# A change to a kernel

A Trainium2 kernel in raw Bass. Each change is traced through the code before it is run; then its result is given, and at the end why.

## The inputs

The reference program's inputs, by name, type and shape:

~~~text
x: float32 [2, 256, 64, 64]
L0_conv_w_qkv: float32 [768, 256]
L0_conv_w_proj: float32 [256, 256]
L1_conv_g_w: float32 [256, 256]
L1_conv_g_b: float32 [256]
L1_conv_theta_w: float32 [64, 64]
L1_conv_theta_b: float32 [64]
L1_conv_phi_w: float32 [64, 192]
L1_conv_phi_b: float32 [64]
L1_conv_W_w: float32 [256, 256]
L1_conv_W_b: float32 [256]
L1_conv_bn_gamma: float32 [256]
L1_conv_bn_beta: float32 [256]
L1_conv_bn_mean: float32 [256]
L1_conv_bn_var: float32 [256]
~~~

## The kernel

This version passes the check below. Parts that the changes do not touch are left out, as marked.

~~~python
from contextlib import ExitStack
import concourse.bass as bass
from concourse import mybir
ALU = mybir.AluOpType
ACT = mybir.ActivationFunctionType
AX = mybir.AxisListType
F32 = mybir.dt.float32
F16 = mybir.dt.float16
BF16 = mybir.dt.bfloat16
I32 = mybir.dt.int32
B, C, H, W = 2, 256, 64, 64
N = H * W
CT = C // 128
HEADS, D = 8, 32
G = 4
NG = HEADS // G
CH = 512
NC = N // CH
JT = N // 128
CM = C // 4
M = N // 4
MT = M // 128
LP = G * CH // 128
EPS = 1e-5
QS = 16.0
MW = 1024.0
MW1 = 256.0
SCORE1 = 1.0 / (QS * QS)
PS = 1024.0
WS = 256.0
YS = 1.0 / (QS * WS)
# ... lines 32 to 43 stand in the diff
    return 1 if k <= 2 else 2 if k <= 4 else k - 2
# ... lines 45 to 63 stand in the diff
    with ExitStack() as root:
        used = {}
        def unique(name):
            used[name] = used.get(name, 0) + 1
            return name if used[name] == 1 else f"{name}_{used[name]}"
        def sb(ctx, name, shape, dt=F32):
            return ctx.enter_context(nc.sbuf_tensor(unique(name), shape, dt))
        def sem(ctx, name):
            return ctx.enter_context(nc.semaphore(unique(name)))
        scores6 = root.enter_context(nc.psum_tensor("scores6", [128, 6 * CH], F32))
        bank = [scores6[:, i * 3 * CH:(i + 1) * 3 * CH] for i in range(2)]
        buf = [scores6[:, i * 2 * CH:(i + 1) * 2 * CH] for i in range(NBUF)]
        psOL = root.enter_context(nc.psum_tensor("psOL", [128, 2 * CH], F32))
        psO, psL = psOL[:, 0:CH], psOL[:, CH:2 * CH]
        def slot(i):
            return scores6[:, (i % 6) * CH:(i % 6 + 1) * CH]
        wq_sb = sb(root, "wq_sb", [128, CT, 3 * C])
        wp_sb = sb(root, "wp_sb", [128, CT, C])
        cw = [sb(root, f"cw_{n}", [128, CT, CM + CM + C], F16) for n in ("hi", "lo")]
        col = sb(root, "col", [128, CT, 8])
        tb_sb = sb(root, "tb_sb", [CM, 2])
        sA = sb(root, "sA", [128, CT, 4])
        epsc = sb(root, "epsc", [128, 1])
        ident = sb(root, "ident", [128, 128])
        ones = sb(root, "ones", [128, D])
        X = sb(root, "X", [128, CT, N])
        O = sb(root, "O", [128, CT, N])
        heads = sb(root, "heads", [128, 128], BF16)
        safe = sb(root, "safe", [1, 1], I32)
        L = sb(root, "L", [128, CH])
        Ls = sb(root, "Ls", [128, NG, NC, LP])
        def end_phase(ctx, sems):
            with nc.Block() as block:
                @block.gpsimd
                def _(pool):
                    for s in sems[0::5]:
                        pool.sem_clear(s)
                @block.vector
                def _(dve):
                    for s in sems[1::5]:
                        dve.sem_clear(s)
                @block.scalar
                def _(act):
                    for s in sems[2::5]:
                        act.sem_clear(s)
                @block.tensor
                def _(pe):
                    for s in sems[3::5]:
                        pe.sem_clear(s)
                @block.sync
                def _(sp):
                    for s in sems[4::5]:
                        sp.sem_clear(s)
        with ExitStack() as ctx:
# ... lines 118 to 123 left out
            s_sq = sem(ctx, "s_sq")
# ... lines 125 to 133 left out
            with nc.Block() as block:
                @block.sync
                def _(sp):
                    for dst, src in loads:
                        sp.dma_start(dst, src).then_inc(s_w, 16)
                    sp.wait_ge(s_zero, 2)
                    for dst, src in small:
                        sp.dma_start(dst, src).then_inc(s_w, 16)
                    sp.wait_ge(s_w, 16 * (len(loads) + len(small)))
                @block.gpsimd
                def _(pool):
                    nc.gpsimd.memset(ident[:], 0.0).then_inc(s_id, 1)
                    pool.wait_ge(s_id, 1)
                    nc.gpsimd.affine_select(out=ident[:], in_=ident[:], compare_op=ALU.not_equal, fill=1.0,
                                            base=0, pattern=[[-1, 128]], channel_multiplier=1).then_inc(s_id, 1)
                    pool.wait_ge(s_id, 2)
                @block.vector
                def _(dve):
# ... lines 152 to 156 left out
                    for h in range(G):
                        last = nc.vector.memset(heads[h * D:(h + 1) * D, h * D:(h + 1) * D], 1.0)
# ... lines 159 to 167 left out
                    nc.vector.reciprocal(sA[:, :, 1], sA[:, :, 0]).then_inc(s_bn, 1)
                    dve.wait_ge(s_sq, 1)
                    nc.vector.tensor_tensor(sA[:, :, 1], sA[:, :, 0], col[:, :, 2], ALU.mult).then_inc(s_bn, 1)
                    nc.vector.tensor_tensor(col[:, :, 6], col[:, :, 1], col[:, :, 4], ALU.subtract).then_inc(s_bn, 1)
                    dve.wait_ge(s_bn, 4)
                    nc.vector.tensor_tensor(col[:, :, 7], col[:, :, 6], sA[:, :, 1], ALU.mult).then_inc(s_bn, 1)
                    dve.wait_ge(s_bn, 5)
                    nc.vector.tensor_tensor(sA[:, :, 2], col[:, :, 7], col[:, :, 3], ALU.add).then_inc(s_bn, 1)
                    nc.vector.tensor_scalar(sA[:, :, 3], sA[:, :, 1], 1.0 / (PS * QS), None, ALU.mult).then_inc(s_bn, 1)
                    dve.wait_ge(s_bn, 7)
                @block.scalar
                def _(act):
                    act.wait_ge(s_w, 16 * (len(loads) + len(small)))
                    nc.scalar.activation(cw[0][:], cw32[:], ACT.Copy, scale=WS).then_inc(s_cw, 1)
                    act.wait_ge(s_bn, 2)
                    nc.scalar.activation(sA[:, :, 0], sA[:, :, 1], ACT.Sqrt).then_inc(s_sq, 1)
# ... lines 184 to 201 stand in the diff
                        s_st = sem(c2, "s_st")
                        s_sq = sem(c2, "s_sqr")
                        s_nm = sem(c2, "s_nm")
                        s_nx = sem(c2, "s_nx")
# ... lines 206 to 212 stand in the diff
                            def _(pe):
                                def norms(u):
                                    pe.wait_ge(s_sq, u + 1)
                                    if u >= 2:
                                        pe.wait_ge(s_nx, u - 1)
                                    nc.tensor.matmul((psO, psL)[u % 2], heads[:], sq[u % 2][:], start=True, stop=True
                                                     ).then_inc(s_nm, 1)
                                for u in range(NU):
                                    k, c = divmod(u, NC)
                                    if u >= 6:
                                        pe.wait_ge(s_ev, u - 5)
                                    if g == 0 and k == 0:
                                        pe.wait_ge(s_x[c], 16)
                                    for t in range(CT):
                                        w = wq_sb[:, t, k * C + g * 128:k * C + (g + 1) * 128]
                                        last = nc.tensor.matmul(slot(u), w, X[:, t, c * CH:(c + 1) * CH],
# ... lines 229 to 232 left out
                                for q in range(JT // 4):
                                    if q >= 6:
                                        pe.wait_ge(s_ve, q - 5)
                                    else:
                                        pe.wait_ge(s_ev, NU + q - 5)
                                    for r in range(4):
                                        j = 4 * q + r
                                        for t in range(CT):
                                            last = nc.tensor.matmul(
                                                slot(NU + q)[:, r * 128:(r + 1) * 128], X[:, t, j * 128:(j + 1) * 128],
                                                wq_sb[:, t, 2 * C + g * 128:2 * C + (g + 1) * 128],
                                                start=(t == 0), stop=(t == CT - 1))
                                    last.then_inc(s_vm, 1)
                                    if q < 2:
                                        norms(NU - 2 + q)
                                    if q == 3:
                                        pe.wait_ge(s_b, 2)
                                        nc.tensor.transpose(psO[0:1, 0:128], bound[:, 2:3], ident[:, :]).then_inc(s_nm, 1)
                            @block.scalar
# ... lines 252 to 265 stand in the diff
                                    nc.scalar.copy(V[:, 4 * q:4 * q + 4, :].rearrange("p j n -> p (j n)"), slot(NU + q)
                                                   ).then_inc(s_ve, 1)
                            @block.vector
                            def _(dve):
                                def largest(u):
                                    dve.wait_ge(s_nm, u + 1)
# ... lines 272 to 281 stand in the diff
                                largest(NU - 2)
                                largest(NU - 1)
                                dve.wait_ge(s_nx, NU)
                                nc.vector.tensor_reduce(bound[:, 0:2], nmax[:].rearrange("p (k c) -> p k c", k=2),
                                                        AX.X, ALU.max).then_inc(s_b, 1)
                                dve.wait_ge(s_b, 1)
                                nc.vector.tensor_tensor(bound[:, 2:3], bound[:, 0:1], bound[:, 1:2], ALU.mult
                                                        ).then_inc(s_b, 1)
                                dve.wait_ge(s_nm, NU + 1)
                                nc.vector.tensor_reduce(bound[0:1, 3:4], psO[0:1, 0:128], AX.X, ALU.max).then_inc(s_b, 1)
                                dve.wait_ge(s_b, 3)
                                nc.vector.tensor_scalar(safe[:], bound[0:1, 3:4], (LIMIT / SCORE) ** 2, None, ALU.is_le
                                                        ).then_inc(s_b, 1)
                                for q in range(0, JT // 4, 2):
                                    dve.wait_ge(s_vm, q + 1)
                                    if q:
                                        dve.wait_ge(s_ve, q)
# ... lines 299 to 389 stand in the diff
                        s_ready = sem(c2, "s_ready")
                        s_exp = sem(c2, "s_exp")
                        s_pv = sem(c2, "s_pv")
                        s_add = sem(c2, "s_add")
                        s_sum = sem(c2, "s_sum")
                        s_o_free = sem(c2, "s_o_free")
                        s_l_free = sem(c2, "s_l_free")
                        s_out = sem(c2, "s_out")
                        s_inv = sem(c2, "s_inv")
                        s_r = sem(c2, "s_ri")
# ... lines 400 to 416 stand in the diff
                                        last = nc.tensor.matmul(psO[h * D:(h + 1) * D, :],
                                                                V[:, j, h * D:(h + 1) * D],
# ... lines 419 to 508 stand in the diff
                                            dve.wait_ge(s_add, (c + 1) * ADDS + n - (sum_of(n) != sum_of(n - 1)))
                                            old = acc[:, sum_of(n)]
                                        nc.vector.tensor_tensor(acc[:, sum_of(n)], old, new, ALU.add).then_inc(s_add, 1)
                                        if n == ADDS // 2 and not first:
                                            dve.wait_ge(s_out, 16 * (c + 1))
                                            nc.vector.reciprocal(Ls[:, g, bass.ds(c - 1, 1), :],
                                                                 Ls[:, g, bass.ds(c - 1, 1), :]).then_inc(s_inv, 1)
                                chunk(0, True)
                                with dve.Fori(1, NC) as c:
# ... lines 518 to 532 stand in the diff
                s_ww = sem(ctx, "s_ww")
                Yh = sb(ctx, "Yh", [128, CT, N], F16)
                Yl = sb(ctx, "Yl", [128, CT, N], F16)
                s_yh = sem(ctx, "s_yh")
                s_yl = sem(ctx, "s_yl")
                s_rec = sem(ctx, "s_rec")
                s_mm = sem(ctx, "s_mm1")
                s_ev = sem(ctx, "s_ev1")
                with ExitStack() as c2:
                    R = sb(c2, "R", [128, CT, N])
# ... lines 543 to 545 left out
                    with nc.Block() as block:
                        @block.sync
                        def _(sp):
                            def spread(c):
                                cs = slice(c * CH, (c + 1) * CH)
# ... lines 551 to 567 left out
                        def _(dve):
                            def normalise(c):
                                cs = slice(c * CH, (c + 1) * CH)
# ... lines 571 to 573 left out
                            def low(u):
                                c, t = divmod(u, CT)
                                cs = slice(c * CH, (c + 1) * CH)
# ... lines 577 to 583 left out
                            for u in range(NC * CT):
# ... lines 585 to 587 left out
                                cs = slice(c * CH, (c + 1) * CH)
# ... lines 589 to 596 left out
                        def _(act):
                            for u in range(NC * CT):
                                c, t = divmod(u, CT)
                                act.wait_ge(s_ev, u + 1)
                                nc.scalar.activation(Yh[:, t, c * CH:(c + 1) * CH], X[:, t, c * CH:(c + 1) * CH],
                                                     ACT.Copy, scale=QS).then_inc(s_yh, 1)
# ... lines 603 to 616 left out
                TB = sb(ctx, "TB", [128, N], F16)
                PA = sb(ctx, "PA", [128, M], F16)
                PB = sb(ctx, "PB", [128, M], F16)
# ... lines 620 to 622 left out
                with ExitStack() as c2:
# ... lines 624 to 632 left out
                    UN = 4
                    with nc.Block() as block:
                        @block.gpsimd
                        def _(pool):
                            nc.gpsimd.memset(TB[CM:128, :].bitcast(F32), 0.0).then_inc(s_pad, 1)
                            nc.gpsimd.memset(PB[CM:128, :].bitcast(F32), 0.0).then_inc(s_pad, 1)
                            pool.wait_ge(s_pad, 2)
                            nc.gpsimd.memset(PB[CM:CM + 1, :], MW1).then_inc(s_pad, 1)
                            pool.wait_ge(s_pad, 3)
# ... lines 642 to 710 left out
                        def _(sp):
                            sp.wait_ge(s_hi, NC)
                            sp.dma_start(TB[0:CM, :], TA[0:CM, :]).then_inc(s_cp, 16)
                            sp.wait_ge(s_hi, NC + 1)
                            sp.dma_start(PA[CM:128, :], PA[0:CM, :]).then_inc(s_cp, 16)
                            sp.wait_ge(s_cp, 32)
# ... lines 717 to 756 left out
                        def _(pool):
                            for i in range(JT):
                                pool.wait_ge(s_mx, i + 1)
                                nc.gpsimd.tensor_scalar(m16[:, i:i + 1], mx[:, i:i + 1], -SCORE1, None, ALU.mult
                                                        ).then_inc(s_m16, 1)
                                pool.wait_ge(s_m16, i + 1)
                                nc.gpsimd.tensor_copy(stat[:, 0, i:i + 1], m16[:, i:i + 1]).then_inc(s_mb, 1)
# ... lines 764 to 780 left out
                            def scores(c, p, k):
                                o = NE * p + k
                                for r in range(SZ[k]):
                                    m = slice((3 * k + r) * 128, (3 * k + r + 1) * 128)
                                    dst = bank[o % 2][:, r * CH:(r + 1) * CH]
                                    nc.tensor.matmul(dst, PA[:, m], TA[:, bass.ds(c * CH, CH)], start=True, stop=False)
                                    last = nc.tensor.matmul(dst, PB[:, m], TB[:, bass.ds(c * CH, CH)],
                                                            start=False, stop=True)
                                last.then_inc(s_s, 1)
# ... lines 790 to 944 left out
~~~

## The check

Each version is built for the chip and then run in the instruction-level simulator with its race detector on. The run must end, and the outputs must be finite and agree with the reference within bounds. A version can fail by a data race, a semaphore race, a deadlock, NaN or inf, wrong values, a read of memory that it has not written, or a refusal by the build. The simulator fills memory that was never written with NaN and refuses most reads of bytes that still belong to an earlier tile.

## Change 1, to the kernel above

~~~diff
--- before.py
+++ after.py
@@ -32,12 +32,9 @@
 LIMIT = 60.0
 SCORE = 1.0 / (QS * QS * float(D) ** 0.5)
 RING = 4
-SIZES = ([2, 2] * 15 + [2, 1, 1]) * 2
 NBUF = 3
-NOPS = len(SIZES)
-UNITS = JT * G
-STARTS = [sum(SIZES[:o]) for o in range(NOPS)]
-SUM_PE = [9, 20, 31]
+LAG = 2
+SUM_PE = [7, 15, 23, 31]
 SUM_V = [j for j in range(JT) if j not in SUM_PE]
 def adds_through(j):
     k = sum(1 for t in SUM_V if t <= j)
@@ -45,19 +42,11 @@
 ADDS = adds_through(JT - 1)
 def sum_of(n):
     return n % 2 if n < 2 else (n + ADDS) % 2
-DONE_BY = [next(o for o in range(NOPS) if STARTS[o] + SIZES[o] >= G * (j + 1)) for j in range(JT)]
-VALUES_AT = [d + 1 for d in DONE_BY]
-SUMS_AT = [DONE_BY[j] + 2 for j in SUM_PE]
-ACC_AT = [NOPS + 1, NOPS + 3]
-O_AT, L_AT = 3, 8
-WORK = [(at, "values", j) for j, at in enumerate(VALUES_AT)]
-WORK += [(at, "sums", j) for j, at in zip(SUM_PE, SUMS_AT)]
-WORK += [(at, "acc", k) for k, at in enumerate(ACC_AT)]
-TAIL = max(at for at, _, _ in WORK) + 1 - NOPS
-ORDER = sorted((w for w in WORK if w[1] != "values"), key=lambda w: w[0])
-FIRST_SUM, LAST_SUM = ORDER[0][1:], ORDER[-1][1:]
-assert all(at >= DONE_BY[j] for at, what, j in WORK if what != "acc") and FIRST_SUM[0] == "sums"
-assert NOPS % NBUF == 0 and sum(SIZES) == UNITS and SUM_V[:4] == [0, 1, 2, 3]
+NSUM = len(SUM_PE) + 2
+ACC_AFTER = [JT + 1, JT + 2]
+O_AT, L_AT = 3, 9
+TERMS = [(0, 0), (0, 1), (1, 0)]
+assert SUM_V[:4] == [0, 1, 2, 3] and JT % RING == 0
 def conv_seq(nc, x, wqkv, wproj, gw, tw, pw, ww, vectors, biases, out, r_dram, r1_dram):
     x_v = x.rearrange("b (t p) n -> b p t n", p=128)
     out_v = out.rearrange("b (t p) n -> b p t n", p=128)
@@ -184,18 +173,16 @@
             end_phase(ctx, [s_cw, s_w, s_zero, s_id, s_sq, s_bn, s_hd])
         def layer0(b):
             with ExitStack() as ctx:
-                Qst = sb(ctx, "Qst", [128, G, N], F16)
-                Kst = sb(ctx, "Kst", [128, G, N], F16)
+                Q = sb(ctx, "Q", [128, 2, N], F16)
+                K = sb(ctx, "K", [128, 2, N], F16)
                 V = sb(ctx, "V", [128, JT, G * D])
+                QK = (Q, K)
                 s_x = [sem(ctx, f"s_x{c}") for c in range(NC)]
-                s_pad = sem(ctx, "s_pad")
                 s_mm = sem(ctx, "s_mm")
                 s_ev = sem(ctx, "s_ev")
                 s_hi = sem(ctx, "s_hi")
                 for g in range(NG):
                     with ExitStack() as c2:
-                        hi = [sb(c2, f"hi{k}", [128, N], F16) for k in range(2)]
-                        lo = [sb(c2, f"lo{k}", [128, N], F16) for k in range(2)]
                         sq = [sb(c2, f"sq{k}", [128, CH], BF16) for k in range(2)]
                         nmax = sb(c2, "nmax", [128, 2 * NC])
                         bound = sb(c2, "bound", [128, 4])
@@ -206,7 +193,6 @@
                         s_vm = sem(c2, "s_vm")
                         s_ve = sem(c2, "s_ve")
                         s_b = sem(c2, "s_b")
-                        s_z = sem(c2, "s_z")
                         NU = 2 * NC
                         with nc.Block() as block:
                             @block.tensor
@@ -252,14 +238,13 @@
                             def _(act):
                                 for u in range(NU):
                                     k, c = divmod(u, NC)
+                                    cs = slice(c * CH, (c + 1) * CH)
                                     act.wait_ge(s_mm, u + 1)
-                                    nc.scalar.activation(hi[k][:, c * CH:(c + 1) * CH], slot(u), ACT.Copy,
-                                                         scale=QS).then_inc(s_hi, 1)
+                                    nc.scalar.activation(QK[k][:, 0, cs], slot(u), ACT.Copy, scale=QS).then_inc(s_hi, 1)
                                     if u >= 2:
                                         act.wait_ge(s_nm, u - 1)
                                     act.wait_ge(s_hi, u + 1)
-                                    nc.scalar.activation(sq[u % 2][:], hi[k][:, c * CH:(c + 1) * CH], ACT.Square
-                                                         ).then_inc(s_sq, 1)
+                                    nc.scalar.activation(sq[u % 2][:], QK[k][:, 0, cs], ACT.Square).then_inc(s_sq, 1)
                                 for q in range(1, JT // 4, 2):
                                     act.wait_ge(s_vm, q + 1)
                                     act.wait_ge(s_ve, q)
@@ -272,10 +257,10 @@
                                     nc.vector.tensor_reduce(nmax[:, u:u + 1], (psO, psL)[u % 2], AX.X, ALU.max).then_inc(s_nx, 1)
                                 for u in range(NU):
                                     k, c = divmod(u, NC)
+                                    cs = slice(c * CH, (c + 1) * CH)
                                     dve.wait_ge(s_hi, u + 1)
                                     nc.vector.scalar_tensor_tensor(
-                                        out=lo[k][:, c * CH:(c + 1) * CH], in0=slot(u), scalar=QS,
-                                        in1=hi[k][:, c * CH:(c + 1) * CH],
+                                        out=QK[k][:, 1, cs], in0=slot(u), scalar=QS, in1=QK[k][:, 0, cs],
                                         op0=ALU.mult, op1=ALU.subtract).then_inc(s_ev, 1)
                                     if u >= 2:
                                         largest(u - 2)
@@ -299,91 +284,16 @@
                                     nc.vector.tensor_copy(V[:, 4 * q:4 * q + 4, :].rearrange("p j n -> p (j n)"), slot(NU + q)
                                                           ).then_inc(s_ve, 1)
                                 dve.wait_ge(s_b, 4)
-                            @block.gpsimd
-                            def _(pool):
-                                if g:
-                                    nc.gpsimd.memset(Qst[96:97, :, :], 0.0).then_inc(s_z, 1)
-                                else:
-                                    nc.gpsimd.memset(Qst[96:128, :, :].bitcast(F32), 0.0).then_inc(s_z, 1)
-                                    nc.gpsimd.memset(Kst[96:128, :, :].bitcast(F32), 0.0).then_inc(s_pad, 1)
-                                    pool.wait_ge(s_pad, 1)
-                                    nc.gpsimd.memset(Kst[96:97, :, :], MW).then_inc(s_pad, 1)
-                                    pool.wait_ge(s_pad, 2)
-                                pool.wait_ge(s_z, 1)
                             @block.sync
                             def _(sp):
                                 if g == 0:
                                     for c in range(NC):
                                         sp.dma_start(X[:, :, c * CH:(c + 1) * CH], x_v[b, :, :, c * CH:(c + 1) * CH]
                                                      ).then_inc(s_x[c], 16)
-                                n = 0
                                 if g:
                                     sp.dma_start(Ls[:, g - 1, NC - 1, :], L[0:128:D, :]).then_inc(s_st, 16)
-                                    n += 16
-                                for k, dst, parts in ((0, Qst, (hi[0], lo[0], hi[0])), (1, Kst, (hi[1], hi[1], lo[1]))):
-                                    sp.wait_ge(s_ev, NC * (k + 1))
-                                    for h in range(G):
-                                        for r, part in enumerate(parts):
-                                            sp.dma_start(dst[r * D:(r + 1) * D, h, :],
-                                                         part[h * D:(h + 1) * D, :]).then_inc(s_st, 16)
-                                            n += 16
-                                sp.wait_ge(s_st, n)
-                        end_phase(c2, s_x + [s_pad, s_mm, s_ev, s_hi, s_st, s_sq, s_nm, s_nx, s_vm, s_ve, s_b, s_z])
-                    known_safe = nc.values_load(safe[0:1, 0:1], min_val=0, max_val=1)
-                    with ExitStack() as c2, nc.If(known_safe < 1):
-                        mp = sb(c2, "mp", [128, G, JT, 3])
-                        mcol = sb(c2, "mcol", [128, G * JT])
-                        mrow = sb(c2, "mrow", [128, 128], F16)
-                        s_s = sem(c2, "s_s")
-                        s_m = sem(c2, "s_m")
-                        s_t = sem(c2, "s_t")
-                        s_r = sem(c2, "s_r")
-                        parts = [(0, 3), (3, 6), (6, 8)]
-                        n_it = G * len(parts)
-                        with nc.Block() as block:
-                            @block.gpsimd
-                            def _(pool):
-                                pool.sem_inc(s_m, 2)
-                            @block.tensor
-                            def _(pe):
-                                with pe.Fori(0, JT) as it:
-                                    for h in range(G):
-                                        for k, (c0, c1) in enumerate(parts):
-                                            o = h * 3 + k
-                                            pe.wait_ge(s_m, it * n_it + o + 1)
-                                            for c in range(c0, c1):
-                                                last = nc.tensor.matmul(
-                                                    bank[o % 2][:, (c - c0) * CH:(c - c0 + 1) * CH],
-                                                    Qst[0:96, h, bass.ds(it * 128, 128)],
-                                                    Kst[0:96, h, c * CH:(c + 1) * CH], start=True, stop=True)
-                                            last.then_inc(s_s, 1)
-                                pe.wait_ge(s_t, 1)
-                                nc.tensor.transpose(psL[:, 0:128], mcol[:, :], ident[:, :]).then_inc(s_s, 1)
-                            @block.vector
-                            def _(dve):
-                                with dve.Fori(0, JT) as it:
-                                    for h in range(G):
-                                        for k, (c0, c1) in enumerate(parts):
-                                            o = h * 3 + k
-                                            dve.wait_ge(s_s, it * n_it + o + 1)
-                                            nc.vector.tensor_reduce(
-                                                mp[:, h, bass.ds(it, 1), k], bank[o % 2][:, 0:(c1 - c0) * CH],
-                                                AX.X, ALU.max).then_inc(s_m, 1)
-                                dve.wait_ge(s_m, 2 + JT * n_it)
-                                nc.vector.tensor_reduce(mcol[:, :], mp[:].rearrange("p h i k -> p (h i) k"),
-                                                        AX.X, ALU.max).then_inc(s_t, 1)
-                                dve.wait_ge(s_t, 1)
-                            @block.scalar
-                            def _(act):
-                                act.wait_ge(s_s, JT * n_it + 1)
-                                nc.scalar.mul(mrow[:, :], psL[:, 0:128], -1.0 / MW).then_inc(s_t, 1)
-                            @block.sync
-                            def _(sp):
-                                sp.wait_ge(s_t, 2)
-                                for h in range(G):
-                                    sp.dma_start(Qst[96:97, h, :], mrow[h * JT:(h + 1) * JT, :]).then_inc(s_r, 16)
-                                sp.wait_ge(s_r, 16 * G)
-                        end_phase(c2, [s_s, s_m, s_t, s_r])
+                                    sp.wait_ge(s_st, 16)
+                        end_phase(c2, s_x + [s_mm, s_ev, s_hi, s_st, s_sq, s_nm, s_nx, s_vm, s_ve, s_b])
                     with ExitStack() as c2:
                         P = sb(c2, "P", [128, RING * G, CH])
                         acc = sb(c2, "acc", [128, 2, G, CH])
@@ -400,17 +310,19 @@
                         with nc.Block() as block:
                             @block.tensor
                             def _(pe):
-                                def scores(before, o, c):
-                                    if before is not None:
-                                        pe.wait_ge(s_exp, before)
-                                    for k in range(SIZES[o]):
-                                        j, h = divmod(STARTS[o] + k, G)
-                                        last = nc.tensor.matmul(buf[o % NBUF][:, k * CH:(k + 1) * CH],
-                                                                Kst[:, h, j * 128:(j + 1) * 128],
-                                                                Qst[:, h, bass.ds(c * CH, CH)], start=True, stop=True)
+                                def scores(c, j):
+                                    cs = slice(c * CH, (c + 1) * CH)
+                                    for n, (kp, qp) in enumerate(TERMS):
+                                        for h in range(G):
+                                            rows = slice(h * D, (h + 1) * D)
+                                            dst = buf[(2 * (c * JT + j) + h // 2) % NBUF]
+                                            last = nc.tensor.matmul(dst[:, (h % 2) * CH:(h % 2 + 1) * CH],
+                                                                    K[rows, kp, j * 128:(j + 1) * 128],
+                                                                    Q[rows, qp, cs], start=(n == 0), stop=(n == 2))
                                     last.then_inc(s_ready, 1)
-                                def values(c, j):
-                                    pe.wait_ge(s_exp, c * NOPS + DONE_BY[j] + 1)
+                                def values(c, j, waits):
+                                    if waits:
+                                        pe.wait_ge(s_exp, c * 2 * JT + 2 * j + 2)
                                     if j == 0:
                                         pe.wait_ge(s_o_free, c + 1)
                                     for h in range(G):
@@ -419,90 +331,83 @@
                                                                 P[:, (j % RING) * G + h, :],
                                                                 start=(j == 0), stop=(j == JT - 1))
                                     last.then_inc(s_pv, 1)
-                                def row_sums(c, what, j):
-                                    if (what, j) == FIRST_SUM:
+                                def direct_sums(c, j):
+                                    if j == SUM_PE[0]:
                                         pe.wait_ge(s_l_free, c + 1)
-                                    if what == "acc":
-                                        pe.wait_ge(s_add, (c + 2) * ADDS - 1 + j)
                                     for h in range(G):
-                                        src = acc[:, j, h, :] if what == "acc" else P[:, (j % RING) * G + h, :]
-                                        last = nc.tensor.matmul(psL[h * D:(h + 1) * D, :], ones[:], src,
-                                                                start=(what, j) == FIRST_SUM,
-                                                                stop=(what, j) == LAST_SUM)
+                                        last = nc.tensor.matmul(psL[h * D:(h + 1) * D, :], ones[:],
+                                                                P[:, (j % RING) * G + h, :],
+                                                                start=(j == SUM_PE[0]), stop=False)
                                     last.then_inc(s_sum, 1)
-                                def work(c, at):
-                                    for when, what, j in WORK:
-                                        if when == at:
-                                            values(c, j) if what == "values" else row_sums(c, what, j)
-                                def inside(c, last):
-                                    for o in range(TAIL, NOPS + TAIL):
-                                        if o + NBUF < NOPS:
-                                            scores(c * NOPS + o + 1, o + NBUF, c)
-                                        elif not last:
-                                            scores(c * NOPS + o + 1, o + NBUF - NOPS, c + 1)
-                                        work(c, o)
-                                        if o >= NOPS and not last:
-                                            work(c + 1, o - NOPS)
-                                for o in range(NBUF):
-                                    scores(None, o, 0)
-                                for o in range(TAIL):
-                                    scores(o + 1, o + NBUF, 0)
-                                    work(0, o)
-                                with pe.Fori(0, NC - 1) as c:
-                                    inside(c, False)
-                                inside(NC - 1, True)
+                                def flush(c, k):
+                                    pe.wait_ge(s_add, (c + 2) * ADDS - 1 + k)
+                                    for h in range(G):
+                                        last = nc.tensor.matmul(psL[h * D:(h + 1) * D, :], ones[:], acc[:, k, h, :],
+                                                                start=False, stop=(k == 1))
+                                    last.then_inc(s_sum, 1)
+                                for n in range(LAG):
+                                    if n:
+                                        pe.wait_ge(s_exp, 2 * n - 1)
+                                    scores(0, n)
+                                for n in range(NC * JT + max(ACC_AFTER) - JT + 1):
+                                    c, i = divmod(n, JT)
+                                    if n + LAG < NC * JT:
+                                        pe.wait_ge(s_exp, 2 * (n + LAG) - 1)
+                                        scores(*divmod(n + LAG, JT))
+                                    if n < NC * JT:
+                                        values(c, i, n + LAG >= NC * JT)
+                                        if i in SUM_PE:
+                                            direct_sums(c, i)
+                                    if n >= JT and i + JT in ACC_AFTER:
+                                        flush(c - 1, ACC_AFTER.index(i + JT))
                             @block.scalar
                             def _(act):
                                 def output_out(c):
                                     act.wait_ge(s_pv, RING + (c + 1) * JT)
-                                    nc.scalar.copy(O[:, g, bass.ds(c * CH, CH)], psO).then_inc(s_o_free, 1)
+                                    nc.scalar.copy(O[:, g, c * CH:(c + 1) * CH], psO).then_inc(s_o_free, 1)
                                 def sums_out(c):
-                                    act.wait_ge(s_sum, (c + 2) * len(ORDER))
+                                    act.wait_ge(s_sum, (c + 2) * NSUM)
                                     act.wait_ge(s_out, 16 * (c + 1))
                                     nc.scalar.copy(L[:], psL).then_inc(s_l_free, 1)
-                                def chunk(c, first):
-                                    for o in range(NOPS):
-                                        if o == O_AT and not first:
+                                def chunk(c):
+                                    for o in range(2 * JT):
+                                        if o == O_AT and c:
                                             output_out(c - 1)
-                                        if o == L_AT and not first:
+                                        if o == L_AT and c:
                                             sums_out(c - 1)
-                                        act.wait_ge(s_ready, c * NOPS + o + 1)
-                                        u0 = STARTS[o]
-                                        j0, j1 = u0 // G, (u0 + SIZES[o] - 1) // G
-                                        if j0 != j1 or u0 % G == 0:
-                                            act.wait_ge(s_pv, c * JT + j1 + 1)
-                                            before = (j1 - RING) % JT
+                                        j, pair = divmod(o, 2)
+                                        act.wait_ge(s_ready, c * JT + j + 1)
+                                        if pair == 0:
+                                            act.wait_ge(s_pv, c * JT + j + 1)
+                                            before = (j - RING) % JT
                                             if before in SUM_PE:
-                                                n = ORDER.index((SUMS_AT[SUM_PE.index(before)], "sums", before)) + 1
-                                                act.wait_ge(s_sum, (c + (j1 >= RING)) * len(ORDER) + n)
-                                            if j1 >= RING:
-                                                act.wait_ge(s_add, (c + 1) * ADDS + adds_through(j1 - RING))
+                                                act.wait_ge(s_sum, (c + (j >= RING)) * NSUM + SUM_PE.index(before) + 1)
+                                            if j >= RING:
+                                                act.wait_ge(s_add, (c + 1) * ADDS + adds_through(j - RING))
                                             else:
-                                                act.wait_ge(s_add, c * ADDS + adds_through(j1 - RING + JT))
-                                        r = u0 % (RING * G)
-                                        s3 = buf[o % NBUF][:, 0:SIZES[o] * CH].rearrange("p (u n) -> p u n", n=CH)
-                                        nc.scalar.activation(P[:, r:r + SIZES[o], :], s3, ACT.Exp,
-                                                             scale=SCORE).then_inc(s_exp, 1)
-                                chunk(0, True)
-                                with act.Fori(1, NC) as c:
-                                    chunk(c, False)
+                                                act.wait_ge(s_add, c * ADDS + adds_through(j - RING + JT))
+                                        r = (j % RING) * G + 2 * pair
+                                        s3 = buf[(2 * JT * c + o) % NBUF].rearrange("p (u n) -> p u n", n=CH)
+                                        nc.scalar.activation(P[:, r:r + 2, :], s3, ACT.Exp, scale=SCORE).then_inc(s_exp, 1)
+                                for c in range(NC):
+                                    chunk(c)
                                 output_out(NC - 1)
                                 sums_out(NC - 1)
                             @block.vector
                             def _(dve):
                                 dve.sem_inc(s_pv, RING)
                                 dve.sem_inc(s_add, ADDS)
-                                dve.sem_inc(s_sum, len(ORDER))
+                                dve.sem_inc(s_sum, NSUM)
                                 dve.sem_inc(s_o_free, 1)
                                 dve.sem_inc(s_l_free, 1)
                                 dve.sem_inc(s_out, 16)
                                 def chunk(c, first):
                                     for n in range(ADDS):
                                         j = SUM_V[2 * n + 1] if n < 2 else SUM_V[n + 2]
-                                        dve.wait_ge(s_exp, c * NOPS + DONE_BY[j] + 1)
+                                        dve.wait_ge(s_exp, c * 2 * JT + 2 * j + 2)
                                         new = P[:, (j % RING) * G:(j % RING + 1) * G, :]
                                         if n < 2:
-                                            dve.wait_ge(s_sum, c * len(ORDER) + ORDER.index((ACC_AT[n], "acc", n)) + 1)
+                                            dve.wait_ge(s_sum, c * NSUM + len(SUM_PE) + n + 1)
                                             j0 = SUM_V[2 * n]
                                             old = P[:, (j0 % RING) * G:(j0 % RING + 1) * G, :]
                                         else:
@@ -518,15 +423,123 @@
                                     chunk(c, False)
                             @block.sync
                             def _(sp):
-                                with sp.Fori(0, NC - 1) as c:
+                                def sums_home(c):
                                     sp.wait_ge(s_l_free, c + 2)
                                     sp.dma_start(Ls[:, g, bass.ds(c, 1), :], L[0:128:D, :]).then_inc(s_out, 16)
                                     sp.wait_ge(s_inv, c + 1)
                                     sp.dma_start(r_dram[b, g * G:(g + 1) * G, bass.ds(c * CH, CH)],
                                                  Ls[:, g, bass.ds(c, 1), :]).then_inc(s_r, 16)
+                                with sp.Fori(0, NC - 1) as c:
+                                    sums_home(c)
                                 sp.wait_ge(s_l_free, NC + 1)
                                 sp.wait_ge(s_r, 16 * (NC - 1))
                         end_phase(c2, [s_ready, s_exp, s_pv, s_add, s_sum, s_o_free, s_l_free, s_out, s_inv, s_r])
+                    known_safe = nc.values_load(safe[0:1, 0:1], min_val=0, max_val=1)
+                    with ExitStack() as c2, nc.If(known_safe < 1):
+                        Qst = sb(c2, "Qst", [128, N], F16)
+                        Kst = sb(c2, "Kst", [128, N], F16)
+                        Pg = sb(c2, "Pg", [128, 2, CH])
+                        rec = sb(c2, "rec", [128, CH])
+                        mp = sb(c2, "mp", [128, JT, 2])
+                        mcol = sb(c2, "mcol", [128, JT])
+                        mrow = sb(c2, "mrow", [JT, 128], F16)
+                        one = sb(c2, "one", [128, JT])
+                        s_st = sem(c2, "s_gst")
+                        s_set = sem(c2, "s_gset")
+                        s_s = sem(c2, "s_gs")
+                        s_m = sem(c2, "s_gm")
+                        s_t = sem(c2, "s_gt")
+                        s_p = sem(c2, "s_gp")
+                        s_o = sem(c2, "s_go")
+                        s_rec = sem(c2, "s_grec")
+                        for h in range(G):
+                            rows = slice(h * D, (h + 1) * D)
+                            with nc.Block() as block:
+                                @block.vector
+                                def _(dve):
+                                    nc.vector.memset(Qst[96:128, :], 0.0)
+                                    nc.vector.memset(Kst[96:128, :], 0.0).then_inc(s_set, 1)
+                                    dve.wait_ge(s_set, 1)
+                                    nc.vector.memset(Kst[96:97, :], MW)
+                                    nc.vector.memset(L[:], 1.0)
+                                    nc.vector.memset(Ls[:, g, NC - 1, :], 1.0)
+                                    nc.vector.memset(one[:], 1.0).then_inc(s_set, 1)
+                                    dve.sem_inc(s_m, 1)
+                                    with dve.Fori(0, JT) as it:
+                                        for k in range(2):
+                                            dve.wait_ge(s_s, it * 2 + k + 1)
+                                            nc.vector.tensor_reduce(mp[:, bass.ds(it, 1), k], scores6[:, 0:4 * CH],
+                                                                    AX.X, ALU.max).then_inc(s_m, 1)
+                                    dve.wait_ge(s_m, 2 * JT + 1)
+                                    nc.vector.tensor_reduce(mcol[:, :], mp[:], AX.X, ALU.max).then_inc(s_t, 1)
+                                @block.tensor
+                                def _(pe):
+                                    pe.wait_ge(s_set, 2)
+                                    pe.wait_ge(s_st, 16 * 7)
+                                    with pe.Fori(0, JT) as it:
+                                        for k in range(2):
+                                            pe.wait_ge(s_m, it * 2 + k + 1)
+                                            for c in range(4):
+                                                last = nc.tensor.matmul(
+                                                    scores6[:, c * CH:(c + 1) * CH], Qst[0:96, bass.ds(it * 128, 128)],
+                                                    Kst[0:96, (4 * k + c) * CH:(4 * k + c + 1) * CH], start=True, stop=True)
+                                            last.then_inc(s_s, 1)
+                                    pe.wait_ge(s_t, 1)
+                                    nc.tensor.transpose(psL[0:JT, 0:128], mcol[:, :], ident[:, :]).then_inc(s_t, 1)
+                                @block.scalar
+                                def _(act):
+                                    act.wait_ge(s_t, 2)
+                                    nc.scalar.mul(mrow[:, :], psL[0:JT, 0:128], -1.0 / MW).then_inc(s_t, 1)
+                                @block.sync
+                                def _(sp):
+                                    for dst, parts in ((Qst, ((Q, 0), (Q, 1), (Q, 0))), (Kst, ((K, 0), (K, 0), (K, 1)))):
+                                        for r, (src, part) in enumerate(parts):
+                                            sp.dma_start(dst[r * D:(r + 1) * D, :], src[rows, part, :]).then_inc(s_st, 16)
+                                    sp.wait_ge(s_set, 2)
+                                    sp.dma_start(r_dram[b, g * G + h, :].rearrange("(p n) -> p n", p=128), one[:]
+                                                 ).then_inc(s_st, 16)
+                                    sp.wait_ge(s_t, 3)
+                                    sp.dma_start(Qst[96:97, :], mrow[:, :]).then_inc(s_st, 16)
+                                    sp.wait_ge(s_st, 16 * 8)
+                            end_phase(c2, [s_st, s_set, s_s, s_m, s_t])
+                            with nc.Block() as block:
+                                @block.tensor
+                                def _(pe):
+                                    with pe.Fori(0, NC) as c:
+                                        for j in range(JT):
+                                            pe.wait_ge(s_p, c * JT + j + 1)
+                                            nc.tensor.matmul(scores6[:, (j % 2) * CH:(j % 2 + 1) * CH],
+                                                             Kst[:, j * 128:(j + 1) * 128],
+                                                             Qst[:, bass.ds(c * CH, CH)], start=True, stop=True
+                                                             ).then_inc(s_s, 1)
+                                            pe.wait_ge(s_p, c * JT + j + 3)
+                                            if j == 0:
+                                                pe.wait_ge(s_o, c + 1)
+                                            nc.tensor.matmul(psO[rows, :], V[:, j, rows], Pg[:, j % 2, :],
+                                                             start=(j == 0), stop=(j == JT - 1))
+                                            nc.tensor.matmul(psL[rows, :], ones[:], Pg[:, j % 2, :],
+                                                             start=(j == 0), stop=(j == JT - 1)).then_inc(s_t, 1)
+                                @block.scalar
+                                def _(act):
+                                    act.sem_inc(s_t, 2)
+                                    act.sem_inc(s_p, 2)
+                                    with act.Fori(0, NC) as c:
+                                        for j in range(JT):
+                                            act.wait_ge(s_s, c * JT + j + 1)
+                                            act.wait_ge(s_t, c * JT + j + 1)
+                                            nc.scalar.activation(Pg[:, j % 2, :], scores6[:, (j % 2) * CH:(j % 2 + 1) * CH],
+                                                                 ACT.Exp, scale=SCORE).then_inc(s_p, 1)
+                                @block.vector
+                                def _(dve):
+                                    dve.sem_inc(s_o, 1)
+                                    with dve.Fori(0, NC) as c:
+                                        dve.wait_ge(s_t, (c + 1) * JT + 2)
+                                        nc.vector.reciprocal(rec[rows, :], psL[rows, :]).then_inc(s_rec, 1)
+                                        dve.wait_ge(s_rec, c + 1)
+                                        nc.vector.tensor_tensor(O[rows, g, bass.ds(c * CH, CH)], psO[rows, :], rec[rows, :],
+                                                                ALU.mult).then_inc(s_o, 1)
+                                    dve.wait_ge(s_o, NC + 1)
+                            end_phase(c2, [s_s, s_t, s_p, s_o, s_rec])
         def layer1(b):
             with ExitStack() as ctx:
                 ww_sb = sb(ctx, "ww_sb", [128, CT, C])
~~~

### Trace

1. Hunks in order.
 - Constants: `SIZES`/`WORK` tables give way to `LAG = 2`, `SUM_PE = [7, 15, 23, 31]`, `NSUM`, `ACC_AFTER = [33, 34]`, `TERMS`, `O_AT, L_AT = 3, 9`.
 - Layer 0 tensors: `Qst`/`Kst` [128, G, N] become `Q`/`K` [128, 2, N]; `hi`, `lo`, `s_pad`, `s_z` go.
 - Projection block: ACT writes `QK[k][:, 0, cs]`, DVE writes `QK[k][:, 1, cs]`; the Pool block and stacking DMAs go.
 - The guard moves from before the attention to after it.
 - Attention PE: three 32-row matmuls per head into `buf` pairs; new `values`, `direct_sums`, `flush`; chunks unrolled.
 - Attention ACT: 64 two-head exps per chunk, unrolled. DVE: new wait numbers. SP: `sums_home` in a `Fori`.
 - Guard: per-head `Qst`, `Kst`, `Pg`, maximum pass, then a recompute into `O`.

2. Constants. `SUM_V` has 28 entries (0–6, 8–14, 16–22, 24–30). `adds_through(31)` is 28 − 2 = 26, so `ADDS` = 26, which is even, and `sum_of(n)` is n % 2. The last adds are n = 24 into acc 0 and n = 25 into acc 1. The index `SUM_V[n + 2]` reaches 27, the last entry. `NSUM` = 6. Both asserts hold.

3. Projection block. Does DVE read hi before ACT lands it? `dve.wait_ge(s_hi, u + 1)` closes that, and the in0 operand is the only PSUM input. SP used to wait for `s_ev`; who now does? PE's `pe.wait_ge(s_ev, NU + q - 5)` at q = 5 reaches 16, every increment. Without the stacking DMAs `s_st` is 16 at most, waited when g = 1 and never raised when g = 0. `s_b` still reaches 4. The Pool padding was needed only for 128-row contraction; the fast path now reads `K[rows, kp, ...]` and `Q[rows, qp, ...]`, 32 written rows each, so no unwritten row enters.

4. Operand legality of the score matmul. lhsT and rhs start at partition 32h, both fp16, 128 output rows and 512 fp32 columns, one bank. The Trainium skill's TensorE page lists row starts 0/32/64/96 for 32-row slices. Its PSUM page warns that different row tiles may not write one bank together. `dst` is `buf[... + h // 2]`, half h % 2: four heads, four banks. Step m = 0 uses buf 0 (h 0,1) and buf 1 (h 2,3). m = 1 uses buf 2 and buf 0, so head 2 takes head 0's old bank, but only after the exp wait of step 5. Each group has its bank alone, so interleaving the three terms with `start=(n == 0)` clears nobody else's bits. The terms hi·hi, hi·lo, lo·hi equal the old stacked products.

5. Buffer reuse. Scores m use the buffers of exp ops 2m − 3 and 2m − 2. The wait is `2 * (n + LAG) - 1` = 2m − 1, so ops 0..2m − 2 are done. m = 1 waits 1 (op 0 read buf 0, rewritten now). m = 2 waits 3 and writes bufs 1 and 2, used by ops 1 and 2. m = 255 waits 509. Op 2m − 1 may still read buf (2m − 1) % 3, which is neither of the two written. `s_ready` rises on the last matmul only; the TensorE page states matmuls complete in program order, so all four banks are complete.

6. Do `values` read finished P without an explicit wait? At step n the scores wait already gave s_exp ≥ 2n + 3, above the needed 2n + 2. The last two steps have `waits` true: 510 and 512. Closed.

7. P slot reuse. Exp of j = 4 needs s_pv ≥ 5, that is RING plus values 0. j = 11 follows j = 7 in the slot: s_sum ≥ 6 + 1, the first direct sum. For j = 3 in chunk 1, before = 31: s_sum ≥ 6 + 4, matching 6 initial plus four direct sums. Its s_add is 26 + 26, all of chunk 0. Pair 1 follows pair 0's waits on the same engine.

8. Sum order on PE. Chunk 0 gives direct 7, 15, 23, 31 (s_sum 7–10), then flush at n = 33 and 34 (11, 12). DVE chunk 1, n = 0 waits 6 + 4 + 0 + 1 = 11, flush 0 done before acc 0 is overwritten; n = 1 waits 12. `flush(c, 0)` waits (c + 2)·26 − 1, so adds through n = 24 are in; k = 1 waits for all 26. The start flag sits on j = 7 and stop on flush 1; the heads occupy different quadrants of psL.

9. Is there a cycle at a chunk boundary? At step i = 0 of chunk c, PE needs exp op 2, whose scores (j = 1) were issued a step earlier. `values` j = 0 then waits `s_o_free`, released by `output_out` before op 3, which needs only chunk c − 1's values. At i = 2, PE needs op 6, then flushes. `sums_out` comes before op 9, after op 8, whose scores PE issued at i = 2 ahead of that flush; the flush needs only old adds. Exp j = 4 needs DVE add 0, which needs flush 0 at i = 1. After its add n = 13, DVE waits for `s_out` of the previous chunk, obtainable from op 9 onward; ACT needs the next add much later (j = 22). No cycle.

10. Tail. The PE range is 259, so n = 257 and 258 flush chunk 7; n = 1, 2 do not flush because `n >= JT` fails. ACT's closing waits are s_pv 260 and s_sum 54, both exact totals. `sums_out(7)` waits s_out 128 = 16 + 7·16, also exact. SP gets `s_inv` 7 from DVE's chunks 1–7.

11. Semaphores raised by two engines. PE's first s_sum increment waits on `s_l_free`, which DVE raises after its own s_sum credit. PE's s_pv depends on exps, which need DVE's credit of 4. SP's s_out needs `sums_out(0)`, which waits for DVE's 16. Could ACT's s_o_free meet PE's first wait? `output_out(0)` needs chunk 0's values, which already passed it. Ordered.

12. Space. Q and K take 32 KiB against 64 KiB before, `hi`/`lo` vanish, and the guard's tensors (under 30 KiB) open after P and acc (48 KiB) close. The footprint shrinks.

13. Guard. Its DMA wait is 6 + 1 transfers = 16·7, then the eighth after `s_t` 3 (DVE, PE, ACT in chain). `mrow` [32, 128] to one 4096-element row was a shape used before; `one` [128, 32] matches N/128. The transpose gives [32, 128]. In the second block, scores j wait s_p j + 1, which is exp j − 2 with credit 2; values wait j + 3, exp j; Pg reuse waits s_t j + 1; psO reuse waits `s_o`. `safe` was written two blocks earlier. For unsafe inputs the unshifted exp would now run first and may overflow on the way before being overwritten; the printed lines do not show the input range, so this stays a small risk.

14. Weighing. No certain fault appears. The riskiest access is the row-tiled score write into a bank another head used one step earlier; `pe.wait_ge(s_exp, 2 * (n + LAG) - 1)` closes it. Residual risks are the builder's handling of 32-row operands at partition 96 and inputs that reach the guard. The forecast is a pass.

Verdict before the run: it passes the check (chance of passing: 83 in 100).

### Result

The version failed with a data race.

~~~text
RaceCondition: Single-core race (core 0)
WRITE(safe) without proper synchronization with prior op READ(safe) which is Pool_sequencer instruction #49, but this WRITE is only synchronized with Pool_sequencer instructions through #48.
Prior Instruction I-7196 :  PL TensorLoad out=[R[Pool_tmp_load_safe_7195]] in=[dt.int32@safe_set:[[1, 1], [1, 1]]] 
Current Instruction I-10111 : DVE TensorScalarPtr wait:S[s_b_2]>=3 out=[dt.int32@safe_set:[[1, 1], [1, 1]]] in=[dt.float32@bound_2_set+3:[[4, 1], [1, 1]], 7549747200.000001] op0=AluOpType.is_le reverse0=False op1=AluOpType.bypass reverse1=False apply_transpose=False is_tensor_scalar_addr=False is_scalar_tensor_tensor=False is_tensor_tensor_scan=False negate_second_output=False  update:S[s_b_2]++1
~~~

## Trying a fix

The message says that DVE's write of `safe` (I-10111, which waits `s_b_2` >= 3, the bound block of the second head group) is ordered after Pool_sequencer instructions through #48, while #49, the TensorLoad I-7196, still reads `safe`. The load comes from `nc.values_load(safe[0:1, 0:1], ...)`. Change 1 moved that line behind the attention's `end_phase`. When the guard is not taken, g = 1's projection block follows at once; its DVE `tensor_scalar(safe[:], ...)` waits only on semaphores fed by PE, ACT and DVE, and Pool's work there is gone. Formerly the attention block and its `end_phase` lay between load and next write. A repair can put a join of all engines after the load. Loading just before the attention's `end_phase` supplies one and keeps the guard last, with the loaded value held only across the clears.

~~~diff
--- before.py
+++ after.py
@@ -434,6 +434,6 @@
                                 sp.wait_ge(s_l_free, NC + 1)
                                 sp.wait_ge(s_r, 16 * (NC - 1))
+                        known_safe = nc.values_load(safe[0:1, 0:1], min_val=0, max_val=1)
                         end_phase(c2, [s_ready, s_exp, s_pv, s_add, s_sum, s_o_free, s_l_free, s_out, s_inv, s_r])
-                    known_safe = nc.values_load(safe[0:1, 0:1], min_val=0, max_val=1)
                     with ExitStack() as c2, nc.If(known_safe < 1):
                         Qst = sb(c2, "Qst", [128, N], F16)
~~~

Every engine's load now precedes its part in the `end_phase` block, whose closing join precedes the next projection block, so DVE's write of `safe` follows Pool's read. No semaphore count or tensor changes. The new risk is that the loaded value must survive ten semaphore clears before `nc.If`; those lines rewrite no value. A later fault in the second group, the second batch or the guard may still be hidden. A pass is likely. Chance of passing: 82 in 100.

The patched version passed the check.

The pass confirms that reading `safe` ahead of the attention's `end_phase` orders each load before the next group's write; the patched version was not run on a chip. This cures the fault and keeps the guard after the attention. It gives up only the load's place directly before `nc.If`. The "closing join" is inferred from the pass and from how phases are built, since no printed line shows it. The message names only Pool's load, so that the other engines load `safe` too is inferred from all of them meeting the `nc.If`. If SP loads it, SP's load was uncovered as well: in the second group PE skips the `s_x` waits, and no printed line of another engine waits for SP's work before DVE writes `safe`. The same `end_phase` covers that load. The run does not show whether the guard was taken.

## Why change 1 failed

The rule that decides the case comes from the message: a write must be synchronized with an earlier read of the same bytes. `safe` is one element reused for every group, so each group's load has to be ordered before the next group's write.

Before the change the load's position protected it. The attention block and its `end_phase` stood between the load and that write, whether or not the `nc.If` body ran.

On a chip (not run), the architecture page calls unsynced concurrent access a real hazard. Harm needs Pool, or SP if it loads `safe`, to lag past the projections and the two flags to differ, so it is unclear.

The trace in hindsight. Step 13 went wrong. It closed the moved read with "`safe` was written two blocks earlier", which tests only whether the value was ready. It never asked who writes `safe` next. The count is also off: projection, `end_phase`, attention and `end_phase` make four blocks, the write being in the first.

Step 3 asked what the removed Pool block had padded, but not what Pool still does in that phase. Only the old Pool code waited on its `s_z` and `s_pad`, so it never ordered the load for DVE. The protection was the load's old position, and the patched version restores it by putting one `end_phase` behind the load.

Following the `for g in range(NG)` loop into its second trip with the `If` skipped would have shown that no printed wait or block between the load and `nc.vector.tensor_scalar(safe[:], ...)` covers Pool. Step 14 therefore ranked the row-tiled score write as the riskiest access when the moved flag read was.

To carry over. When a register load is moved to the end of a loop body, find the next trip's write of the same bytes and check that each loading engine is ordered before it, with the conditional block skipped.
